# A change to a kernel

A Trainium2 kernel in raw Bass. Each change is traced through the code before it is run; then its result is given, and at the end why.

## The inputs

From the reference program:

~~~python
kernel_name = 'mk_flamingo_gated_d1_seqx_r4_828ff6'
~~~

The reference program's inputs, by name, type and shape:

~~~text
x: float32 [8, 256, 1024]
ctx_4096: float32 [8, 256, 1024]
g_xattn: float32 [1]
g_ffn: float32 [1]
L0_ffn_W: float32 [1024, 1024]
L0_ffn_b: float32 [1024]
L0_ffn_A: float32 [16, 16, 1024]
L0_ffn_B: float32 [16, 1024, 16]
L0_ffn_probs: float32 [16]
~~~

## The kernel

This version passes the check below. Parts that the changes do not touch are left out, as marked.

~~~python
from contextlib import ExitStack
import concourse.bass as bass
from concourse import mybir
F32 = mybir.dt.float32
F32R = mybir.dt.float32r
BF16 = mybir.dt.bfloat16
ALU = mybir.AluOpType
ACT = mybir.ActivationFunctionType
P = 128
BATCH, L, D = 8, 256, 1024
HALF = D // 2
UNITS = 2 * BATCH
TILES = HALF // P
KD = D // P
E, R = 16, 16
TOPK = 11
GONE = -3.0e38
EPS = 1e-5
FC, FS, NC, NS, IDENT = 0, P, 2 * P, 3 * P, 4 * P
MASK, NSIN = IDENT + P, IDENT + P + 1
CORR_C, CORR_S = NSIN + 1, NSIN + 1 + L
OUT = CORR_S + L
TABLE = OUT + 4 * L
T_FILLS = 6
XW_FILLS = 5
P1_STEPS = 4
P2_STEPS = 5
TOP_STEPS = 23
RS_STEPS = (5, 4)
FIX_STEPS = 4
RING = 4
PREPARED_PE = {(-1, "scores"): (0, 2), (-1, "end"): (2, 4), (0, "values"): (4, 8), (0, "scores"): (8, 10),
               (0, "end"): (10, 11), (1, "values"): (11, 16)}
PREPARED_ACT = {(-1, "scores"): (0, 2), (0, "softmax"): (2, 6), (0, "values"): (6, 7), (0, "scores"): (7, 9), (0, "end"): (9, 11),
                (1, "softmax"): (11, 16)}
PREPARED_DVE = {(-1, "end"): (0, 2), (0, "max"): (2, 3), (0, "replaced"): (3, 4), (0, "max again"): (4, 5),
# ... lines 37 to 39 left out
def live(v, n):
    return not isinstance(v, int) or 0 <= v < n
def some(v):
    return not isinstance(v, int) or v > 0
def most(v, n):
    return min(v, n) if isinstance(v, int) else v
def blocks(prepared, slot, place):
    return range(*prepared.get((slot, place), (0, 0))) if isinstance(slot, int) else ()
def apart(eng, turns):
    eng.sem_inc(turns, 1)
def build(nc, x, ctx_kv, v_last, g_attn, g_ffn, W, bias, A, B, probs, table, out):
    with ExitStack() as ctx:
        def sb(name, shape, dt=F32):
            return ctx.enter_context(nc.sbuf_tensor(name, shape, dt))
        def sem(name):
            return ctx.enter_context(nc.semaphore(name))
        tab = sb("tab", [P, TABLE])
        w_hi = sb("w_hi", [P, KD, D], F32R)
        w_lo = sb("w_lo", [P, KD, D], F32R)
        xr = sb("xr", [P, RING, 2, D])
        qh = sb("qh", [P, 2, HALF])
        vt = sb("vt", [P, 2, D])
        vl = sb("vl", [P, D])
        eq, oq, ev, ov = (sb(n, [P, HALF]) for n in ("eq", "oq", "ev", "ov"))
        Q = sb("Q", [P, 2, HALF])
        Q_cross = sb("Q_cross", [P, 2, HALF])
        V = sb("V", [P, 2, 4, HALF])
        Wsp = sb("Wsp", [P, 4, HALF])
        W_cross = sb("W_cross", [P, 4, HALF])
        wfold = sb("wfold", [P, 2, HALF])
        corr = sb("corr", [P, TILES, L])
        left = sb("left", [P, TILES, L])
        prob = sb("prob", [P, TILES, L])
        top = sb("top", [P, TILES, 16])
        top_rel = sb("top_rel", [P, TILES, TOPK])
# ... lines 75 to 86 left out
        g_in, g_t = sb("g_in", [P, 2]), sb("g_t", [P, 2])
        pr = sb("pr", [P, 2])
        t_ps, xw_ps, c_ps, fo_ps = (ctx.enter_context(nc.psum_tensor(n, [P, 2, 512], F32))
                                    for n in ("t_ps", "xw_ps", "c_ps", "fo_ps"))
        pB = xr[:, 3, :, :]
        A_sb = [xhat, gbias]
        spare = [xr[:, 2, :, :].rearrange("p r d -> p (r d)")
                 ] + [a[:, :, :].rearrange("p k n -> p (k n)") for a in (Wsp, W_cross)]
        W_rows = [spare[k // 2 % 3][:, k % 2 * D:(k % 2 + 1) * D] for k in range(KD)]
        ident = tab[:, IDENT:IDENT + P]
        mask = tab[:, MASK:MASK + 1]
        ld_tab, ld_x, ld_v, ld_vl, ld_g = (sem(n) for n in ("ld_tab", "ld_x", "ld_v", "ld_vl", "ld_g"))
        ld_B, ld_A, ld_probs, ld_bias = (sem(n) for n in ("ld_B", "ld_A", "ld_probs", "ld_bias"))
        ld_W = [sem(f"ld_W{k}") for k in range(KD)]
        ld_basis = sem("ld_basis")
        st_out = [sem("st_lo"), sem("st_hi")]
        g_ready, gbias_ready, basis_ready, consts_ready = (sem(n) for n in ("g_ready", "gbias_ready", "basis_ready",
                                                                           "consts_ready"))
        pB_done, prep_full, prep_sum, prep_hi, prep_lo = (sem(n) for n in ("pB_done", "prep_full", "prep_sum",
                                                                          "prep_hi", "prep_lo"))
        xw_full, xw_evac, t_full, t_evac = (sem(n) for n in ("xw_full", "xw_evac", "t_full", "t_evac"))
        ft_full, ft_hi, ft_lo, f_full, f_evac = (sem(n) for n in ("ft_full", "ft_hi", "ft_lo", "f_full", "f_evac"))
        o_full, x1_step, c_full, c_evac = (sem(n) for n in ("o_full", "x1_step", "c_full", "c_evac"))
        top_step, top_act, exp_done = (sem(n) for n in ("top_step", "top_act", "exp_done"))
        p1_step, p2_step, nyq1, nyq2, fix_step = (sem(n) for n in ("p1_step", "p2_step", "nyq1", "nyq2", "fix_step"))
# ... lines 112 to 117 left out
        def x_tile(b, r):
            return xr[:, b & (RING - 1), r, :]
        def x_half(b, r, h):
            return xr[:, b & (RING - 1), r, h * HALF:(h + 1) * HALF]
        def all_slots(eng, slot):
            for i in (-1, 0, 1):
                slot(i, 0)
                slot(i, 1)
            with eng.Fori(2, 7) as i:
                slot(i, 0)
                slot(i, 1)
            for i in (7, 8, 9):
                slot(i, 0)
                slot(i, 1)
        @block.sync
        def _(sp):
            sp.dma_start(xr[:, 0, :, :], x[0]).then_inc(ld_x, 16)
            sp.dma_start(tab[:, 0:CORR_C], table[:, 0:CORR_C]).then_inc(ld_tab, 16)
            sp.dma_start(vt[:, :, :], ctx_kv[0]).then_inc(ld_v, 16)
            sp.dma_start(g_in[:, 0:1], g_attn.partition_broadcast(P)).then_inc(ld_g, 16)
            sp.dma_start(g_in[:, 1:2], g_ffn.partition_broadcast(P)).then_inc(ld_g, 16)
            sp.dma_start(vl[:, :], v_last[0].partition_broadcast(P)).then_inc(ld_vl, 16)
            for q in range(2):
                sp.dma_start(pr[:, q:q + 1],
                             probs[q * 8:(q + 1) * 8].unsqueeze(1).broadcast_to((8, R)).unsqueeze(2)
                             ).then_inc(ld_probs, 16)
            sp.dma_start(pB, B.rearrange("(a p) o -> p a o", p=P)).then_inc(ld_B, 16)
            for q in range(2):
                sp.dma_start(A_sb[q][:, :], A.rearrange("e r d -> (e r) d")[q * P:(q + 1) * P]).then_inc(ld_A, 16)
            sp.dma_start(tab[:, CORR_C:TABLE], table[:, CORR_C:TABLE]).then_inc(ld_basis, 16)
            for k in range(6):
                sp.dma_start(W_rows[k], W[k * P:(k + 1) * P]).then_inc(ld_W[k], 16)
            sp.wait_ge(ld_x, 16)
            sp.dma_start(xr[:, 1, :, :], x[1]).then_inc(ld_x, 16)
            sp.wait_ge(kv_fold, 4)
            sp.wait_ge(ld_v, 16)
            sp.dma_start(vt[:, :, :], ctx_kv[1]).then_inc(ld_v, 16)
            for k in (6, 7):
                sp.wait_ge(prep_lo, 2 * (k - 5))
                sp.dma_start(W_rows[k], W[k * P:(k + 1) * P]).then_inc(ld_W[k], 16)
            def body(i):
                if live(i - 2, BATCH):
                    sp.wait_ge(f_evac, 2 * (i - 2) + 2)
                    apart(sp, sp_turns)
                    sp.dma_start(out[i - 2, 1], x_tile(i - 2, 1)).then_inc(st_out[1], 16)
                if live(i + 1, BATCH):
                    sp.wait_ge(fix_step, FIX_STEPS * (2 * i + 2))
                    sp.wait_ge(ld_vl, 16 * (i + 1))
                    sp.dma_start(vl[:, :], v_last[i + 1].partition_broadcast(P)).then_inc(ld_vl, 16)
                if live(i - 1, BATCH):
                    sp.wait_ge(f_evac, 2 * (i - 1) + 1)
                    apart(sp, sp_turns)
                    sp.dma_start(out[i - 1, 0], x_tile(i - 1, 0)).then_inc(st_out[0], 16)
                if live(i + 2, BATCH):
                    sp.wait_ge(kv_fold, 4 * (i + 2))
                    apart(sp, sp_turns)
                    sp.wait_ge(ld_v, 16 * (i + 2))
                    sp.dma_start(vt[:, :, :], ctx_kv[i + 2]).then_inc(ld_v, 16)
                    if not isinstance(i, int) or i >= 2:
                        for r in range(2):
                            sp.wait_ge(st_out[r], 16 * (i - 1))
                    else:
                        sp.wait_ge(prep_lo, 2 * KD)
                    sp.wait_ge(ld_x, 16 * (i + 2))
                    apart(sp, sp_turns)
                    sp.dma_start(xr[:, (i + 2) & (RING - 1), :, :], x[i + 2]).then_inc(ld_x, 16)
            body(0)
            sp.dma_start(gbias[:, :], bias.partition_broadcast(P)).then_inc(ld_bias, 16)
            body(1)
            with sp.Fori(2, 6) as i:
                body(i)
            for i in (6, 7, 8, 9):
                body(i)
            for r in range(2):
                sp.wait_ge(st_out[r], 16 * BATCH)
        @block.tensor
        def _(pe):
            mm = nc.tensor.matmul
            pe.wait_ge(ld_tab, 16)
            def prepare_weights(u, place):
                for n in blocks(PREPARED_PE, u, place):
                    k, q = n // 2, n % 2
                    cols = slice(q * HALF, (q + 1) * HALF)
                    if n == 0:
                        pe.wait_ge(ld_A, 32)
                        pe.wait_ge(pB_done, 2)
                    if n >= 2:
                        pe.wait_ge(prep_sum, n - 1)
                    for a in range(2):
                        last = mm(fo_ps[:, q, :], A_sb[a][:, k * P:(k + 1) * P], pB[:, a, cols],
                                  start=(a == 0), stop=(a == 1))
                    last.then_inc(prep_full, 1)
            def transform(v, fills):
                for k in fills:
                    c, src = ((FC, eq), (FS, oq), (FC, ev), (FS, ov), (NC, ov), (NS, ev))[k]
                    if k >= 2 or some(v):
                        pe.wait_ge(t_evac, T_FILLS * v + k - 1)
                    mm(t_ps[:, k % 2, :], tab[:, c:c + P], src[:, :], start=True, stop=True).then_inc(t_full, 1)
            def slot(i, s):
                u = 2 * i + s
                v = u - 1
                if live(v, UNITS):
# ... lines 220 to 222 left out
                    for f in range(2):
                        for t in range(TILES):
                            last = nc.tensor.transpose(xw_ps[:, f, t * P:(t + 1) * P],
                                                       prob[:, t, f * P:(f + 1) * P], ident)
                    last.then_inc(xw_full, 1)
                j = u - 3
                if live(u + 1, UNITS):
# ... lines 230 to 233 left out
                for f in range(2):
                    if live(v, UNITS):
                        for k, (c, fold) in list(enumerate(((FC, 0), (FS, 1), (NC, 1), (NS, 0))))[2 * f:2 * f + 2]:
                            pe.wait_ge(xw_evac, XW_FILLS * v + max(k, 1))
                            mm(xw_ps[:, k % 2, :], tab[:, c:c + P], wfold[:, fold, :],
                               start=True, stop=True).then_inc(xw_full, 1)
                    if live(j, UNITS):
                        if f == 0:
# ... lines 242 to 245 left out
                        for k in range(4):
                            last = nc.tensor.transpose(t_ps[:, f, k * P:(k + 1) * P],
                                                       xhat[:, (4 * f + k) * P:(4 * f + k + 1) * P], ident)
                        last.then_inc(ft_full, 1)
                if live(j, UNITS):
                    pe.wait_ge(x1_step, most(u - 1, UNITS))
# ... lines 252 to 261 left out
                    for q in range(2):
                        for k in range(KD):
                            last = mm(fo_ps[:, q, :], xT_lo[:, k, :], w_hi[:, k, q * HALF:(q + 1) * HALF],
                                      start=False, stop=(k == KD - 1))
                    last.then_inc(f_full, 1)
                prepare_weights(u, "values")
                v = u + 1
                if live(v, UNITS):
                    pe.wait_ge(kv_fold, 2 * (v + 1))
                    if live(j, UNITS):
                        pe.wait_ge(ft_lo, j + 1)
                    transform(v, (2, 3, 4, 5))
                v = u - 1
                if live(v, UNITS):
                    pe.wait_ge(p2_step, P2_STEPS * (v + 1))
                    pe.wait_ge(nyq2, v + 1)
                    if some(v):
                        pe.wait_ge(x1_step, v)
                    else:
                        pe.wait_ge(basis_ready, 1)
                        pe.wait_ge(prep_sum, 2 * KD)
                    if live(j, UNITS):
                        pe.wait_ge(f_evac, j + 1)
                    for r in range(2):
                        for k, spec in enumerate((Wsp[:, 0, :], W_cross[:, 0, :], Wsp[:, 2, :], W_cross[:, 2, :])):
                            c = OUT + k * L + r * P
                            last = mm(fo_ps[:, r, :], tab[:, c:c + P], spec, start=(k == 0), stop=(k == 3))
                    last.then_inc(o_full, 1)
                prepare_weights(u, "scores")
                v = u + 1
                if live(v, UNITS):
                    if isinstance(u, int) and u == -1:
                        pe.wait_ge(ld_basis, 16)
                    pe.wait_ge(p1_step, P1_STEPS * (v + 1))
                    pe.wait_ge(nyq1, v + 1)
                    if some(v):
                        pe.wait_ge(c_evac, 2 * v)
                    for n in range(2):
                        for t in (2 * n, 2 * n + 1):
                            ps = c_ps[:, n, (t % 2) * L:(t % 2 + 1) * L]
                            mm(ps, Q[:, 0, t * P:(t + 1) * P], tab[:, CORR_C:CORR_C + L], start=True, stop=False)
                            last = mm(ps, Q_cross[:, 0, t * P:(t + 1) * P], tab[:, CORR_S:CORR_S + L],
                                      start=False, stop=True)
                        last.then_inc(c_full, 1)
                prepare_weights(u, "end")
            all_slots(pe, slot)
        @block.scalar
        def _(act):
            def prepare_weights(u, place):
                for n in blocks(PREPARED_ACT, u, place):
                    k, q = n // 2, n % 2
                    cols = slice(q * HALF, (q + 1) * HALF)
                    act.wait_ge(prep_sum, n + 1)
                    nc.scalar.activation(w_hi[:, k, cols], W_rows[k][:, cols], ACT.Copy, scale=g_t[:, 1:2]
                                         ).then_inc(prep_hi, 1)
            def gates():
                act.wait_ge(ld_g, 32)
                nc.scalar.activation(g_t[:, :], g_in[:, :], ACT.Tanh).then_inc(g_ready, 1)
                act.preload_act_table_set("natural_log_exp_and_others")
            def gated_basis():
                act.wait_ge(g_ready, 1)
                act.wait_ge(ld_basis, 16)
                nc.scalar.activation(tab[:, OUT:OUT + 4 * L], tab[:, OUT:OUT + 4 * L], ACT.Copy,
                                     scale=g_t[:, 0:1]).then_inc(basis_ready, 1)
            def normalize(r, b, j):
                act.wait_ge(rs_step[1], RS_STEPS[1] * (b + 1))
                if some(j):
                    act.wait_ge(ft_full, 2 * j)
                apart(act, act_turns)
                nc.scalar.activation(xhat[:, :], x_tile(b, r), ACT.Identity, bias=shift[1][:, r:r + 1],
                                     scale=rstd[1][:, r:r + 1]).then_inc(xhat_done, 1)
            def copy_spectra(v, fills, h):
                for k in fills:
                    act.wait_ge(t_full, T_FILLS * v + k + 1)
                    if k == 0 and some(v):
                        act.wait_ge(c_full, 2 * v)
                    if k == 2 and some(v - 1):
                        act.wait_ge(p2_step, P2_STEPS * (v - 2) + 2)
                    dst = Q[:, k, :] if k < 2 else V[:, h, k - 2, :]
                    nc.scalar.activation(dst, t_ps[:, k % 2, :], ACT.Copy).then_inc(t_evac, 1)
            def next_rows(i):
                scrap = qh[:, :, :].bitcast(BF16)
                act.wait_ge(ld_x, 16 * (i + 2))
                if some(i + 1):
                    act.wait_ge(q_fold, 4 * (i + 1))
                    act.wait_ge(rs_step[0], RS_STEPS[0] * (i + 1))
                apart(act, act_turns)
                for r in range(2):
                    nc.scalar.activation(scrap[:, r, :], x_tile(i + 1, r), ACT.Identity,
                                         accum_out=row_sum[:, r:r + 1]).then_inc(sum_done, 1)
                act.wait_ge(rs_step[0], RS_STEPS[0] * (i + 1) + 1)
                apart(act, act_turns)
                for r in range(2):
                    nc.scalar.activation(scrap[:, r, :], x_tile(i + 1, r), ACT.Square,
                                         bias=minus_mean[:, r:r + 1],
                                         accum_out=row_sq[:, r:r + 1]).then_inc(sq_done, 1)
            def slot(i, s):
                u = 2 * i + s
                if isinstance(u, int) and u == -1:
                    gates()
                v = u - 1
                if live(v, UNITS):
                    act.wait_ge(xw_full, XW_FILLS * v + 1)
                    nc.scalar.activation(wfold[:, :, :], xw_ps[:, :, :], ACT.Copy).then_inc(xw_evac, 1)
                if s == 1 and live(i - 1, BATCH):
                    normalize(0, i - 1, 2 * (i - 1))
                if live(u + 1, UNITS):
                    copy_spectra(u + 1, (0, 1), 1 - s)
                def copy_weight_spectra(fills):
                    for k in fills:
                        act.wait_ge(xw_full, XW_FILLS * v + k + 2)
                        if k == 0 and some(v):
                            act.wait_ge(o_full, v)
                        elif k == 0:
                            act.wait_ge(prep_lo, 8)
                        nc.scalar.activation(Wsp[:, k, :], xw_ps[:, k % 2, :], ACT.Copy).then_inc(xw_evac, 1)
                j = u - 3
                for f in range(2):
                    if live(v, UNITS):
                        copy_weight_spectra((2 * f, 2 * f + 1))
                    if live(j, UNITS):
                        act.wait_ge(ft_full, 2 * j + f + 1)
                        nc.scalar.activation(xT_hi[:, 4 * f:4 * f + 4, :],
                                             t_ps[:, f, :].rearrange("p (k n) -> p k n", k=4),
                                             ACT.Copy).then_inc(ft_hi, 1)
                prepare_weights(u, "softmax")
                if live(u, UNITS):
                    act.wait_ge(top_step, TOP_STEPS * u + 13)
                    nc.scalar.activation(top_exp[:, :, :], top_rel[:, :, :], ACT.Exp).then_inc(top_act, 1)
                    act.wait_ge(top_step, TOP_STEPS * u + 19)
                    nc.scalar.activation(log_sum[:, :], top_sum[:, :], ACT.Ln).then_inc(top_act, 1)
                    act.wait_ge(top_step, TOP_STEPS * u + 20)
                    for t in range(TILES):
                        nc.scalar.activation(prob[:, t, :], corr[:, t, :], ACT.Exp,
                                             bias=exp_bias[:, t:t + 1]).then_inc(exp_done, 1)
                early = not live(j, UNITS) and u != -2
                if s == 0 and live(i + 1, BATCH) and not early:
                    next_rows(i)
                prepare_weights(u, "values")
                v = u + 1
                if live(v, UNITS):
                    copy_spectra(v, (2, 3, 4, 5), 1 - s)
                if s == 0 and live(i + 1, BATCH) and early:
                    next_rows(i)
                if isinstance(u, int) and u == -1:
                    gated_basis()
                w = u + 2
                if live(w, UNITS):
                    act.wait_ge(rs_step[0], RS_STEPS[0] * (i + 2))
                    if some(w):
                        act.wait_ge(q_fold, 2 * w)
                    apart(act, act_turns)
                    for r in range(2):
                        nc.scalar.activation(qh[:, r, :], x_half(i + 1, r, s), ACT.Identity,
                                             bias=shift[0][:, r:r + 1],
                                             scale=rstd[0][:, r:r + 1]).then_inc(qhat_done, 1)
                prepare_weights(u, "scores")
                v = u + 1
                if live(v, UNITS):
                    for n in range(2):
                        act.wait_ge(c_full, 2 * v + n + 1)
                        nc.scalar.activation(corr[:, 2 * n:2 * n + 2, :],
                                             c_ps[:, n, :].rearrange("p (t l) -> p t l", t=2),
                                             ACT.Copy).then_inc(c_evac, 1)
                prepare_weights(u, "end")
                if s == 1 and live(i - 1, BATCH):
# ... lines 428 to 430 left out
        def _(dve):
            tt = nc.vector.tensor_tensor
            stt = nc.vector.scalar_tensor_tensor
            def expert_weights():
                dve.wait_ge(ld_probs, 32)
                dve.wait_ge(ld_B, 16)
                for a in range(2):
                    tt(pB[:, a, :], pB[:, a, :], pr[:, a:a + 1].broadcast_to((P, D)), ALU.mult
                       ).then_inc(pB_done, 1)
            def prepare_weights(u, place):
                for n in blocks(PREPARED_DVE, u, place):
                    k, q = n // 2, n % 2
                    rows = W_rows[k][:, q * HALF:(q + 1) * HALF]
                    dve.wait_ge(ld_W[k], 16)
                    dve.wait_ge(prep_full, n + 1)
                    tt(rows, fo_ps[:, q, :], rows, ALU.add).then_inc(prep_sum, 1)
                    for m in ([n - 1] if n >= 1 else []) + ([n] if n == 2 * KD - 1 else []):
                        k, q = m // 2, m % 2
                        cols = slice(q * HALF, (q + 1) * HALF)
                        dve.wait_ge(prep_hi, m + 1)
                        stt(out=w_lo[:, k, cols], in0=W_rows[k][:, cols], scalar=g_t[:, 1:2],
                            in1=w_hi[:, k, cols].bitcast(F32), op0=ALU.mult, op1=ALU.subtract).then_inc(prep_lo, 1)
            def layer_stats(b, h):
                if h == 0 and some(b):
# ... lines 455 to 465 left out
            def slot(i, s):
# ... lines 467 to 508 left out
                    def pairs(a):
                        return a.rearrange("p (g c) n -> p g c n", g=2)
# ... lines 511 to 522 left out
                if live(v, UNITS):
                    dve.wait_ge(p2_step, p2 + 1)
                    tt(Wsp[:, :, :], V[:, h, :, :], Wsp[:, :, :], ALU.mult).then_inc(p2_step, 1)
                    tt(W_cross[:, 0::2, :], W_cross[:, 0::2, :], W_cross[:, 1::2, :], ALU.subtract
                       ).then_inc(p2_step, 1)
                    dve.wait_ge(p2_step, p2 + 2)
                    stt(out=Wsp[:, 0, :], in0=Wsp[:, 1, :], scalar=mask, in1=Wsp[:, 0, :], op0=ALU.mult,
                        op1=ALU.add).then_inc(p2_step, 1)
                    tt(Wsp[:, 2, :], Wsp[:, 2, :], Wsp[:, 3, :], ALU.add).then_inc(p2_step, 1)
                if live(u, UNITS):
                    dve.wait_ge(exp_done, TILES * (u + 1))
                    stt(out=left[:, :, :], in0=left[:, :, :], scalar=0.95 * GONE, in1=prob[:, :, :],
                        op0=ALU.is_le, op1=ALU.mult).then_inc(top_step, 1)
                    dve.wait_ge(top_step, base + 21)
                    for f, op in enumerate((ALU.add, ALU.subtract)):
# ... lines 538 to 547 left out
                if live(v, UNITS):
                    p1 = P1_STEPS * v
                    K = V[:, h, 0:2, :]
                    if isinstance(u, int) and u == -1:
                        dve.wait_ge(ld_tab, 16)
                    dve.wait_ge(t_evac, T_FILLS * v + 4)
                    if some(v):
                        dve.wait_ge(c_full, 2 * v)
                    tt(Q_cross[:, :, :], Q[:, :, :], K[:, ::-1, :], ALU.mult).then_inc(p1_step, 1)
                    dve.wait_ge(p1_step, p1 + 1)
                    tt(Q[:, :, :], Q[:, :, :], K, ALU.mult).then_inc(p1_step, 1)
                    tt(Q_cross[:, 0, :], Q_cross[:, 0, :], Q_cross[:, 1, :], ALU.subtract).then_inc(p1_step, 1)
                    dve.wait_ge(p1_step, p1 + 2)
                    stt(out=Q[:, 0, :], in0=Q[:, 1, :], scalar=mask, in1=Q[:, 0, :], op0=ALU.mult, op1=ALU.add
                        ).then_inc(p1_step, 1)
                prepare_weights(u, "scores")
                w = u + 2
                if live(w, UNITS):
                    if some(w):
                        dve.wait_ge(t_full, T_FILLS * w)
                    dve.wait_ge(ld_v, 16 * (i + 2))
                    kv = [vt[:, r, s * HALF:(s + 1) * HALF] for r in range(2)]
                    tt(ev[:, :], kv[0], kv[1], ALU.add).then_inc(kv_fold, 1)
                    tt(ov[:, :], kv[0], kv[1], ALU.subtract).then_inc(kv_fold, 1)
                if isinstance(u, int) and u == -2:
                    expert_weights()
                prepare_weights(u, "end")
                v = u - 1
                if live(v, UNITS):
                    b = i - 1 if s == 0 else i
                    dve.wait_ge(o_full, v + 1)
                    rows = xr[:, b & (RING - 1), :, h * HALF:(h + 1) * HALF]
                    tt(rows, rows, fo_ps[:, :, :], ALU.add).then_inc(x1_step, 1)
                    dve.wait_ge(x1_step, v + 1)
                    layer_stats(b, h)
            all_slots(dve, slot)
        @block.gpsimd
        def _(pool):
            ptt = nc.gpsimd.tensor_tensor
            for c, value in enumerate((-0.5, EPS, -1.0, float(L), 1.0 / D, -1.0 / D, 1.0)):
                nc.gpsimd.memset(consts[:, c, :], value).then_inc(consts_ready, 1)
            pool.wait_ge(consts_ready, 7)
            one_row = consts[0:1, 6, 0:1].broadcast_to((1, HALF))
            minus_half, eps, minus_one, steps, one_dth, minus_dth = (consts[:, c, :] for c in range(6))
            def query_scales(b):
                step, done = rs_step[0], RS_STEPS[0] * b
                pool.wait_ge(sum_done, 2 * (b + 1))
                ptt(minus_mean[:, :], row_sum[:, :], minus_dth, ALU.mult).then_inc(step, 1)
                pool.wait_ge(sq_done, 2 * (b + 1))
                ptt(var_eps[0][:, :], row_sq[:, :], one_dth, ALU.mult).then_inc(step, 1)
                pool.wait_ge(step, done + 2)
                ptt(var_eps[0][:, :], var_eps[0][:, :], eps, ALU.add).then_inc(step, 1)
                pool.wait_ge(step, done + 3)
                ptt(rstd[0][:, :], var_eps[0][:, :], minus_half, ALU.pow).then_inc(step, 1)
                pool.wait_ge(step, done + 4)
                ptt(shift[0][:, :], minus_mean[:, :], rstd[0][:, :], ALU.mult).then_inc(step, 1)
            def row_scales(b):
                step, done = rs_step[1], RS_STEPS[1] * b
                pool.wait_ge(mv_done, 2 * (b + 1))
                ptt(var_eps[1][:, :], mv[:, :, 1], eps, ALU.add).then_inc(step, 1)
                pool.wait_ge(step, done + 1)
                ptt(rstd[1][:, :], var_eps[1][:, :], minus_half, ALU.pow).then_inc(step, 1)
                pool.wait_ge(step, done + 2)
                ptt(shift[1][:, :], mv[:, :, 0], rstd[1][:, :], ALU.mult).then_inc(step, 1)
                pool.wait_ge(step, done + 3)
                ptt(shift[1][:, :], shift[1][:, :], minus_one, ALU.mult).then_inc(step, 1)
            def gated_bias(b, r, j):
                pool.wait_ge(xhat_done, j + 1)
                ptt(x_tile(b, r), x_tile(b, r), gbias[:, :], ALU.add).then_inc(gb_added, 1)
            def slot(i, s):
                u = 2 * i + s
                if s == 1 and live(i - 1, BATCH):
                    if isinstance(i, int) and i == 1:
                        pool.wait_ge(ld_bias, 16)
                        pool.wait_ge(g_ready, 1)
                        ptt(gbias[:, :], gbias[:, :], g_t[:, 1:2].broadcast_to((P, D)), ALU.mult
                            ).then_inc(gbias_ready, 1)
                        pool.wait_ge(gbias_ready, 1)
                    gated_bias(i - 1, 0, 2 * (i - 1))
                v = u - 1
                if live(v, UNITS):
                    pool.wait_ge(p2_step, P2_STEPS * (v + 1))
                    ptt(W_cross[0:1, 0, :], Wsp[0:1, 1, :], one_row, ALU.mult).then_inc(nyq2, 1)
                if s == 0 and live(i + 1, BATCH):
                    if some(i + 1):
                        pool.wait_ge(qhat_done, 4 * (i + 1))
                    query_scales(i + 1)
                v = u + 1
                if live(v, UNITS):
                    pool.wait_ge(p1_step, P1_STEPS * (v + 1))
                    ptt(Q_cross[0:1, 0, :], Q[0:1, 1, :], one_row, ALU.mult).then_inc(nyq1, 1)
                w = u + 2
                if live(w, UNITS):
                    if some(w):
                        pool.wait_ge(t_full, T_FILLS * (w - 1) + 2)
                    pool.wait_ge(qhat_done, 2 * (w + 1))
                    ptt(eq[:, :], qh[:, 0, :], qh[:, 1, :], ALU.add).then_inc(q_fold, 1)
                    ptt(oq[:, :], qh[:, 0, :], qh[:, 1, :], ALU.subtract).then_inc(q_fold, 1)
                if s == 0 and live(i - 1, BATCH):
                    if some(i - 1):
                        pool.wait_ge(xhat_done, 2 * (i - 1))
                    row_scales(i - 1)
                v = u + 1
                if live(v, UNITS):
                    h = 1 - s
                    b = i if s == 0 else i + 1
                    cols = slice(h * HALF, (h + 1) * HALF)
                    fix = FIX_STEPS * v
                    pool.wait_ge(ld_vl, 16 * (b + 1))
                    ptt(vl[0:1, cols], vl[0:1, cols], steps[0:1, 0:1].broadcast_to((1, HALF)), ALU.mult
                        ).then_inc(fix_step, 1)
                    pool.wait_ge(fix_step, fix + 1)
                    ptt(V[0:1, h, 0, :], V[0:1, h, 0, :], vl[0:1, cols], ALU.add).then_inc(fix_step, 1)
                    pool.wait_ge(fix_step, fix + 2)
                    ptt(vl[:, cols], vl[:, cols], tab[:, NSIN:NSIN + 1].broadcast_to((P, HALF)), ALU.mult
                        ).then_inc(fix_step, 1)
                    pool.wait_ge(fix_step, fix + 3)
                    pool.wait_ge(t_evac, T_FILLS * (v + 1))
                    ptt(V[:, h, 3, :], V[:, h, 3, :], vl[:, cols], ALU.add).then_inc(fix_step, 1)
                if s == 1 and live(i - 1, BATCH):
                    gated_bias(i - 1, 1, 2 * (i - 1) + 1)
            all_slots(pool, slot)
def constants():
    import numpy as np
    f = np.arange(P)
    n = f + 0.5
    sine_f = f.copy()
    sine_f[0] = P
    odd = (2 * f + 1) * np.pi / L
    t = np.arange(L)
    rows = np.concatenate([t[:P], t[:P - 1:-1]])
    cos, sin = 2 * np.cos(2 * np.pi * np.outer(f, t) / L), -2 * np.sin(2 * np.pi * np.outer(f, t) / L)
    cos[0], sin[0] = 1.0, (-1.0) ** t
    scale = 1.0 / L
    parts = [
        np.cos(2 * np.pi * np.outer(n, f) / L), np.sin(2 * np.pi * np.outer(n, sine_f) / L),
        np.cos(np.outer(n, odd)), np.sin(np.outer(n, odd)),
        np.eye(P), (f > 0)[:, None], (-1.0 / np.sin(odd / 2) / np.where(f == 0, L, 1))[:, None],
        cos * scale, sin * scale,
        cos[:, rows] * scale / 2, sin[:, rows] * scale / 2,
        np.cos(np.outer(odd, rows)) * scale, -np.sin(np.outer(odd, rows)) * scale,
    ]
    return np.ascontiguousarray(np.concatenate(parts, axis=1).astype(np.float32))
def kernel(**inputs):
    import numpy as np
    import concourse.bacc as bacc
    from concourse.bass_utils import run_bass_kernel_spmd
    def paired(a):
        return np.ascontiguousarray(np.stack([a[:, :P], a[:, :P - 1:-1]], axis=2))
    data = {k: np.asarray(v) for k, v in inputs.items()}
    arrays = {
        "x": paired(data["x"]), "ctx": paired(data["ctx_4096"]),
        "v_last": np.ascontiguousarray(data["ctx_4096"][:, L - 1, :]),
        "g_xattn": data["g_xattn"], "g_ffn": data["g_ffn"], "W": data["L0_ffn_W"].T, "b": data["L0_ffn_b"],
        "A": data["L0_ffn_A"],
        "B": data["L0_ffn_B"].transpose(0, 2, 1).reshape(E * R, D), "probs": data["L0_ffn_probs"], "table": constants(),
    }
    arrays = {f"in_{k}": np.ascontiguousarray(v) for k, v in arrays.items()}
    nc = bacc.Bacc("TRN2", target_bir_lowering=False, num_devices=1)
    args = [nc.dram_tensor(k, v.shape, mybir.dt.from_np(v.dtype), kind="ExternalInput").ap()
            for k, v in arrays.items()]
    out = nc.dram_tensor("out", (BATCH, 2, P, D), F32, kind="ExternalOutput").ap()
    build(nc, *args, out)
    r = run_bass_kernel_spmd(nc, [arrays], core_ids=[0])
    got = r.results[0]["out"]
    return np.concatenate([got[:, 0], got[:, 1, ::-1]], axis=1)
~~~

## The check

Each version is built for the chip and then run in the instruction-level simulator with its race detector on. The run must end, and the outputs must be finite and agree with the reference within bounds. A version can fail by a data race, a semaphore race, a deadlock, NaN or inf, wrong values, a read of memory that it has not written, or a refusal by the build. The simulator fills memory that was never written with NaN and refuses most reads of bytes that still belong to an earlier tile.

## Change 1, to the kernel above

~~~diff
--- before.py
+++ after.py
@@ -18,9 +18,9 @@
 EPS = 1e-5
 FC, FS, NC, NS, IDENT = 0, P, 2 * P, 3 * P, 4 * P
 MASK, NSIN = IDENT + P, IDENT + P + 1
-CORR_C, CORR_S = NSIN + 1, NSIN + 1 + L
-OUT = CORR_S + L
-TABLE = OUT + 4 * L
+TABLE = NSIN + 1
+CORR, OUT = 0, 2 * L
+INVERSE = OUT + 4 * L
 T_FILLS = 6
 XW_FILLS = 5
 P1_STEPS = 4
@@ -47,13 +47,18 @@
     return range(*prepared.get((slot, place), (0, 0))) if isinstance(slot, int) else ()
 def apart(eng, turns):
     eng.sem_inc(turns, 1)
-def build(nc, x, ctx_kv, v_last, g_attn, g_ffn, W, bias, A, B, probs, table, out):
+def build(nc, x, ctx_kv, v_last, g_attn, g_ffn, W, bias, A, B, probs, table, inverse, out):
     with ExitStack() as ctx:
         def sb(name, shape, dt=F32):
             return ctx.enter_context(nc.sbuf_tensor(name, shape, dt))
         def sem(name):
             return ctx.enter_context(nc.semaphore(name))
+        def whole_and_split(name, shape):
+            with nc.sbuf_tensor(name, shape, F32) as whole:
+                pass
+            return whole, sb(f"{name}_r", shape, F32R)
         tab = sb("tab", [P, TABLE])
+        inv_hi, inv_lo = sb("inv_hi", [P, INVERSE], F32R), sb("inv_lo", [P, INVERSE], F32R)
         w_hi = sb("w_hi", [P, KD, D], F32R)
         w_lo = sb("w_lo", [P, KD, D], F32R)
         xr = sb("xr", [P, RING, 2, D])
@@ -61,11 +66,11 @@
         vt = sb("vt", [P, 2, D])
         vl = sb("vl", [P, D])
         eq, oq, ev, ov = (sb(n, [P, HALF]) for n in ("eq", "oq", "ev", "ov"))
-        Q = sb("Q", [P, 2, HALF])
-        Q_cross = sb("Q_cross", [P, 2, HALF])
+        QX, QX_r = whole_and_split("QX", [P, 4, HALF])
+        WX, WX_r = whole_and_split("WX", [P, 8, HALF])
+        Q, Q_cross = QX[:, 0:2, :], QX[:, 2:4, :]
+        Wsp, W_cross = WX[:, 0:4, :], WX[:, 4:8, :]
         V = sb("V", [P, 2, 4, HALF])
-        Wsp = sb("Wsp", [P, 4, HALF])
-        W_cross = sb("W_cross", [P, 4, HALF])
         wfold = sb("wfold", [P, 2, HALF])
         corr = sb("corr", [P, TILES, L])
         left = sb("left", [P, TILES, L])
@@ -91,17 +96,19 @@
         pB = xr[:, 3, :, :]
         A_sb = [xhat, gbias]
         spare = [xr[:, 2, :, :].rearrange("p r d -> p (r d)")
-                 ] + [a[:, :, :].rearrange("p k n -> p (k n)") for a in (Wsp, W_cross)]
+                 ] + [WX[:, 4 * a:4 * a + 4, :].rearrange("p k n -> p (k n)") for a in range(2)]
+        inv_corr = corr[:, 0:2, :].rearrange("p t l -> p (t l)")
+        inv_out = prob[:, :, :].rearrange("p t l -> p (t l)")
         W_rows = [spare[k // 2 % 3][:, k % 2 * D:(k % 2 + 1) * D] for k in range(KD)]
         ident = tab[:, IDENT:IDENT + P]
         mask = tab[:, MASK:MASK + 1]
         ld_tab, ld_x, ld_v, ld_vl, ld_g = (sem(n) for n in ("ld_tab", "ld_x", "ld_v", "ld_vl", "ld_g"))
         ld_B, ld_A, ld_probs, ld_bias = (sem(n) for n in ("ld_B", "ld_A", "ld_probs", "ld_bias"))
         ld_W = [sem(f"ld_W{k}") for k in range(KD)]
-        ld_basis = sem("ld_basis")
+        ld_inv, inv_hi_done, inv_lo_done = (sem(n) for n in ("ld_inv", "inv_hi_done", "inv_lo_done"))
+        cs_hi, cs_lo, os_hi, os_lo = (sem(n) for n in ("cs_hi", "cs_lo", "os_hi", "os_lo"))
         st_out = [sem("st_lo"), sem("st_hi")]
-        g_ready, gbias_ready, basis_ready, consts_ready = (sem(n) for n in ("g_ready", "gbias_ready", "basis_ready",
-                                                                           "consts_ready"))
+        g_ready, gbias_ready, consts_ready = (sem(n) for n in ("g_ready", "gbias_ready", "consts_ready"))
         pB_done, prep_full, prep_sum, prep_hi, prep_lo = (sem(n) for n in ("pB_done", "prep_full", "prep_sum",
                                                                           "prep_hi", "prep_lo"))
         xw_full, xw_evac, t_full, t_evac = (sem(n) for n in ("xw_full", "xw_evac", "t_full", "t_evac"))
@@ -132,7 +139,7 @@
         @block.sync
         def _(sp):
             sp.dma_start(xr[:, 0, :, :], x[0]).then_inc(ld_x, 16)
-            sp.dma_start(tab[:, 0:CORR_C], table[:, 0:CORR_C]).then_inc(ld_tab, 16)
+            sp.dma_start(tab[:, :], table).then_inc(ld_tab, 16)
             sp.dma_start(vt[:, :, :], ctx_kv[0]).then_inc(ld_v, 16)
             sp.dma_start(g_in[:, 0:1], g_attn.partition_broadcast(P)).then_inc(ld_g, 16)
             sp.dma_start(g_in[:, 1:2], g_ffn.partition_broadcast(P)).then_inc(ld_g, 16)
@@ -144,7 +151,8 @@
             sp.dma_start(pB, B.rearrange("(a p) o -> p a o", p=P)).then_inc(ld_B, 16)
             for q in range(2):
                 sp.dma_start(A_sb[q][:, :], A.rearrange("e r d -> (e r) d")[q * P:(q + 1) * P]).then_inc(ld_A, 16)
-            sp.dma_start(tab[:, CORR_C:TABLE], table[:, CORR_C:TABLE]).then_inc(ld_basis, 16)
+            sp.dma_start(inv_corr, inverse[:, CORR:OUT]).then_inc(ld_inv, 16)
+            sp.dma_start(inv_out, inverse[:, OUT:INVERSE]).then_inc(ld_inv, 16)
             for k in range(6):
                 sp.dma_start(W_rows[k], W[k * P:(k + 1) * P]).then_inc(ld_W[k], 16)
             sp.wait_ge(ld_x, 16)
@@ -273,35 +281,48 @@
                     transform(v, (2, 3, 4, 5))
                 v = u - 1
                 if live(v, UNITS):
-                    pe.wait_ge(p2_step, P2_STEPS * (v + 1))
-                    pe.wait_ge(nyq2, v + 1)
+                    pe.wait_ge(os_hi, 2 * (v + 1))
                     if some(v):
                         pe.wait_ge(x1_step, v)
                     else:
-                        pe.wait_ge(basis_ready, 1)
+                        pe.wait_ge(inv_hi_done, 2)
+                        pe.wait_ge(inv_lo_done, 2)
                         pe.wait_ge(prep_sum, 2 * KD)
                     if live(j, UNITS):
                         pe.wait_ge(f_evac, j + 1)
+                    planes = (0, 4, 2, 6)
                     for r in range(2):
-                        for k, spec in enumerate((Wsp[:, 0, :], W_cross[:, 0, :], Wsp[:, 2, :], W_cross[:, 2, :])):
+                        for k, plane in enumerate(planes):
                             c = OUT + k * L + r * P
-                            last = mm(fo_ps[:, r, :], tab[:, c:c + P], spec, start=(k == 0), stop=(k == 3))
+                            for basis in (inv_hi, inv_lo):
+                                mm(fo_ps[:, r, :], basis[:, c:c + P], WX_r[:, plane + 1, :],
+                                   start=(k == 0 and basis is inv_hi), stop=False)
+                    pe.wait_ge(os_lo, 2 * (v + 1))
+                    for r in range(2):
+                        for k, plane in enumerate(planes):
+                            c = OUT + k * L + r * P
+                            last = mm(fo_ps[:, r, :], inv_hi[:, c:c + P], WX_r[:, plane, :],
+                                      start=False, stop=(k == 3))
                     last.then_inc(o_full, 1)
                 prepare_weights(u, "scores")
                 v = u + 1
                 if live(v, UNITS):
                     if isinstance(u, int) and u == -1:
-                        pe.wait_ge(ld_basis, 16)
-                    pe.wait_ge(p1_step, P1_STEPS * (v + 1))
-                    pe.wait_ge(nyq1, v + 1)
+                        pe.wait_ge(inv_hi_done, 1)
+                        pe.wait_ge(inv_lo_done, 1)
+                    pe.wait_ge(cs_lo, v + 1)
                     if some(v):
                         pe.wait_ge(c_evac, 2 * v)
                     for n in range(2):
                         for t in (2 * n, 2 * n + 1):
                             ps = c_ps[:, n, (t % 2) * L:(t % 2 + 1) * L]
-                            mm(ps, Q[:, 0, t * P:(t + 1) * P], tab[:, CORR_C:CORR_C + L], start=True, stop=False)
-                            last = mm(ps, Q_cross[:, 0, t * P:(t + 1) * P], tab[:, CORR_S:CORR_S + L],
-                                      start=False, stop=True)
+                            cols = slice(t * P, (t + 1) * P)
+                            for part in range(2):
+                                basis = slice(CORR + part * L, CORR + (part + 1) * L)
+                                hi, lo = QX_r[:, 2 * part + 1, cols], QX_r[:, 2 * part, cols]
+                                mm(ps, hi, inv_hi[:, basis], start=(part == 0), stop=False)
+                                mm(ps, hi, inv_lo[:, basis], start=False, stop=False)
+                                last = mm(ps, lo, inv_hi[:, basis], start=False, stop=(part == 1))
                         last.then_inc(c_full, 1)
                 prepare_weights(u, "end")
             all_slots(pe, slot)
@@ -318,11 +339,12 @@
                 act.wait_ge(ld_g, 32)
                 nc.scalar.activation(g_t[:, :], g_in[:, :], ACT.Tanh).then_inc(g_ready, 1)
                 act.preload_act_table_set("natural_log_exp_and_others")
-            def gated_basis():
+            def inverse_table():
+                act.wait_ge(ld_inv, 32)
+                nc.scalar.activation(inv_hi[:, CORR:OUT], inv_corr, ACT.Copy).then_inc(inv_hi_done, 1)
                 act.wait_ge(g_ready, 1)
-                act.wait_ge(ld_basis, 16)
-                nc.scalar.activation(tab[:, OUT:OUT + 4 * L], tab[:, OUT:OUT + 4 * L], ACT.Copy,
-                                     scale=g_t[:, 0:1]).then_inc(basis_ready, 1)
+                nc.scalar.activation(inv_hi[:, OUT:INVERSE], inv_out, ACT.Copy, scale=g_t[:, 0:1]
+                                     ).then_inc(inv_hi_done, 1)
             def normalize(r, b, j):
                 act.wait_ge(rs_step[1], RS_STEPS[1] * (b + 1))
                 if some(j):
@@ -359,6 +381,7 @@
                 u = 2 * i + s
                 if isinstance(u, int) and u == -1:
                     gates()
+                    inverse_table()
                 v = u - 1
                 if live(v, UNITS):
                     act.wait_ge(xw_full, XW_FILLS * v + 1)
@@ -394,6 +417,12 @@
                     for t in range(TILES):
                         nc.scalar.activation(prob[:, t, :], corr[:, t, :], ACT.Exp,
                                              bias=exp_bias[:, t:t + 1]).then_inc(exp_done, 1)
+                v = u - 1
+                if live(v, UNITS):
+                    act.wait_ge(nyq2, v + 1)
+                    for a in range(2):
+                        nc.scalar.activation(WX_r[:, 4 * a + 1:4 * a + 4:2, :], WX[:, 4 * a:4 * a + 4:2, :], ACT.Copy
+                                             ).then_inc(os_hi, 1)
                 early = not live(j, UNITS) and u != -2
                 if s == 0 and live(i + 1, BATCH) and not early:
                     next_rows(i)
@@ -403,8 +432,6 @@
                     copy_spectra(v, (2, 3, 4, 5), 1 - s)
                 if s == 0 and live(i + 1, BATCH) and early:
                     next_rows(i)
-                if isinstance(u, int) and u == -1:
-                    gated_basis()
                 w = u + 2
                 if live(w, UNITS):
                     act.wait_ge(rs_step[0], RS_STEPS[0] * (i + 2))
@@ -418,6 +445,10 @@
                 prepare_weights(u, "scores")
                 v = u + 1
                 if live(v, UNITS):
+                    act.wait_ge(p1_step, P1_STEPS * (v + 1))
+                    nc.scalar.activation(Q_cross[0:1, 0, :], Q[0:1, 1, :], ACT.Copy).then_inc(nyq1, 1)
+                    act.wait_ge(nyq1, v + 1)
+                    nc.scalar.activation(QX_r[:, 1::2, :], QX[:, 0::2, :], ACT.Copy).then_inc(cs_hi, 1)
                     for n in range(2):
                         act.wait_ge(c_full, 2 * v + n + 1)
                         nc.scalar.activation(corr[:, 2 * n:2 * n + 2, :],
@@ -571,6 +602,18 @@
                     tt(ov[:, :], kv[0], kv[1], ALU.subtract).then_inc(kv_fold, 1)
                 if isinstance(u, int) and u == -2:
                     expert_weights()
+                v = u + 1
+                if live(v, UNITS):
+                    if isinstance(u, int) and u == -1:
+                        dve.wait_ge(inv_hi_done, 2)
+                        tt(inv_lo[:, CORR:OUT], inv_corr, inv_hi[:, CORR:OUT].bitcast(F32), ALU.subtract
+                           ).then_inc(inv_lo_done, 1)
+                        stt(out=inv_lo[:, OUT:INVERSE], in0=inv_out, scalar=g_t[:, 0:1],
+                            in1=inv_hi[:, OUT:INVERSE].bitcast(F32), op0=ALU.mult, op1=ALU.subtract
+                            ).then_inc(inv_lo_done, 1)
+                    dve.wait_ge(cs_hi, v + 1)
+                    tt(QX_r[:, 0::2, :], QX[:, 0::2, :], QX_r[:, 1::2, :].bitcast(F32), ALU.subtract
+                       ).then_inc(cs_lo, 1)
                 prepare_weights(u, "end")
                 v = u - 1
                 if live(v, UNITS):
@@ -628,14 +671,14 @@
                 if live(v, UNITS):
                     pool.wait_ge(p2_step, P2_STEPS * (v + 1))
                     ptt(W_cross[0:1, 0, :], Wsp[0:1, 1, :], one_row, ALU.mult).then_inc(nyq2, 1)
+                    for a in range(2):
+                        pool.wait_ge(os_hi, 2 * v + a + 1)
+                        ptt(WX_r[:, 4 * a:4 * a + 4:2, :], WX[:, 4 * a:4 * a + 4:2, :],
+                            WX_r[:, 4 * a + 1:4 * a + 4:2, :].bitcast(F32), ALU.subtract).then_inc(os_lo, 1)
                 if s == 0 and live(i + 1, BATCH):
                     if some(i + 1):
                         pool.wait_ge(qhat_done, 4 * (i + 1))
                     query_scales(i + 1)
-                v = u + 1
-                if live(v, UNITS):
-                    pool.wait_ge(p1_step, P1_STEPS * (v + 1))
-                    ptt(Q_cross[0:1, 0, :], Q[0:1, 1, :], one_row, ALU.mult).then_inc(nyq1, 1)
                 w = u + 2
                 if live(w, UNITS):
                     if some(w):
@@ -679,15 +722,17 @@
     cos, sin = 2 * np.cos(2 * np.pi * np.outer(f, t) / L), -2 * np.sin(2 * np.pi * np.outer(f, t) / L)
     cos[0], sin[0] = 1.0, (-1.0) ** t
     scale = 1.0 / L
-    parts = [
+    forward = [
         np.cos(2 * np.pi * np.outer(n, f) / L), np.sin(2 * np.pi * np.outer(n, sine_f) / L),
         np.cos(np.outer(n, odd)), np.sin(np.outer(n, odd)),
         np.eye(P), (f > 0)[:, None], (-1.0 / np.sin(odd / 2) / np.where(f == 0, L, 1))[:, None],
+    ]
+    inverse = [
         cos * scale, sin * scale,
         cos[:, rows] * scale / 2, sin[:, rows] * scale / 2,
         np.cos(np.outer(odd, rows)) * scale, -np.sin(np.outer(odd, rows)) * scale,
     ]
-    return np.ascontiguousarray(np.concatenate(parts, axis=1).astype(np.float32))
+    return [np.concatenate(t, axis=1).astype(np.float32) for t in (forward, inverse)]
 def kernel(**inputs):
     import numpy as np
     import concourse.bacc as bacc
@@ -695,12 +740,14 @@
     def paired(a):
         return np.ascontiguousarray(np.stack([a[:, :P], a[:, :P - 1:-1]], axis=2))
     data = {k: np.asarray(v) for k, v in inputs.items()}
+    forward, inverse = constants()
     arrays = {
         "x": paired(data["x"]), "ctx": paired(data["ctx_4096"]),
         "v_last": np.ascontiguousarray(data["ctx_4096"][:, L - 1, :]),
         "g_xattn": data["g_xattn"], "g_ffn": data["g_ffn"], "W": data["L0_ffn_W"].T, "b": data["L0_ffn_b"],
         "A": data["L0_ffn_A"],
-        "B": data["L0_ffn_B"].transpose(0, 2, 1).reshape(E * R, D), "probs": data["L0_ffn_probs"], "table": constants(),
+        "B": data["L0_ffn_B"].transpose(0, 2, 1).reshape(E * R, D), "probs": data["L0_ffn_probs"], "table": forward,
+        "inverse": inverse,
     }
     arrays = {f"in_{k}": np.ascontiguousarray(v) for k, v in arrays.items()}
     nc = bacc.Bacc("TRN2", target_bir_lowering=False, num_devices=1)
~~~

### Trace

1. The diff, in order.
 - Constants: `TABLE` shrinks; `CORR`, `OUT`, `INVERSE` index a second table.
 - `whole_and_split` names the same bytes as F32 (`QX`, `WX`) and F32R (`QX_r`, `WX_r`). `inv_hi` and `inv_lo` are new. `Q`, `Q_cross`, `Wsp`, `W_cross` become views.
 - `inv_corr` and `inv_out` are staged in `corr` and `prob`. New semaphores: `ld_inv`, `inv_hi_done`, `inv_lo_done`, `cs_hi`, `cs_lo`, `os_hi`, `os_lo`.
 - SP: one load of `tab`, two of the inverse table.
 - PE: three-product split matmuls into `fo_ps` and `c_ps`.
 - ACT: `inverse_table`, `os_hi` copies, the Nyquist copy (`nyq1`), `cs_hi`.
 - DVE: `inv_lo`, then `cs_lo`, between `expert_weights` and `prepare_weights(u, "end")`.
 - Pool: `os_lo` added, `nyq1` removed.
 - Host: two tables.

2. Planes. `QX` has planes 0, 1 (`Q`) and 2, 3 (`Q_cross`). `QX_r[:, 1::2]` takes planes 1 and 3 from `QX[:, 0::2]`, planes 0 and 2; the low parts go back in place. PE reads `2 * part + 1` as hi and `2 * part` as lo: 1, 0, then 3, 2. For `WX`, a=0 fills 1, 3 from 0, 2 and a=1 fills 5, 7 from 4, 6; PE uses planes 0, 4, 2, 6 and each plus one. The indices agree. Every matmul on these planes pairs F32R with F32R, and those bytes are last written through an F32R output.

3. Is the staging safe? `inv_corr` is 2·256 columns and `inv_out` 4·256, matching the slices. ACT waits `ld_inv` 32 over two DMAs of 16, the full count. `corr` is first overwritten after `c_full` 1, which follows PE's `inv_lo_done` 1, after DVE's read of `inv_corr`. `prob` is first written in u=0 after `top_step` 20. DVE's read of `inv_out` precedes `cs_lo` 1 on the same strict FIFO, and PE, `c_full` and the scores follow that. `g_t` is read by DVE after `inv_hi_done` 2, itself after `g_ready`. No overlap appears.

4. PSUM groups. `fo_ps[:, r, :]` is 512 fp32, one 2 KiB bank, so leaving both r groups open while waiting for `os_lo` leaves each bank's bits alone. In `c_ps`, two 256-column groups share a bank, but the first finishes all six products before the second's `start=True`. The Trainium skill's PSUM page says that flag clears bits, not data, so the finished sum stays.

5. Output split at u=1, v=0. Pool waits `p2_step` 5, writes row 0 of plane 4 and raises `nyq2` to 1. ACT waits `nyq2` 1 and raises `os_hi` to 1, 2. Pool waits `os_hi` 1 and 2 and raises `os_lo` to 2. PE waits `os_hi` 2, then `os_lo` 2. At v=1 the targets are 4. The next `Wsp` write waits for `o_full` v. Does ACT's softmax before `os_hi` need something Pool now delays? The printed Pool code gives nothing to top-k; DVE's hidden top-k lines (left out) are not judged.

6. Score split, first trip: slot(-1, 1), so u=-1 and v=0, all Python integers. ACT's order near the end is `prepare_weights(u, "scores")`, then `act.wait_ge(p1_step, P1_STEPS * (v + 1))`, the Nyquist copy, `nyq1` 1, then the copy that raises `cs_hi` to 1. DVE's order is the p1 steps (`p1_step` 4), `prepare_weights(u, "scores")`, the `kv_fold` pair, `inv_lo`, `dve.wait_ge(cs_hi, v + 1)`, the `cs_lo` subtraction, `prepare_weights(u, "end")`.

7. Does the weight preparation cross that new wait? The maps are unchanged. `PREPARED_ACT` has `(-1, "scores"): (0, 2)`, so ACT runs n=0 and n=1 there, beginning with `act.wait_ge(prep_sum, n + 1)`, that is `prep_sum` 1. The only printed increment of `prep_sum` is DVE's `tt(rows, fo_ps[:, q, :], rows, ALU.add).then_inc(prep_sum, 1)`. `PREPARED_DVE` begins `(-1, "end"): (0, 2)`, and `(0, "max")` carries on from 2. Blocks 0 and 1 therefore belong to DVE's "end" place of u=-1.

8. Following the values. ACT stops at `prep_sum` ≥ 1 with `prep_sum` = 0. DVE stops at `cs_hi` ≥ 1 with `cs_hi` = 0. ACT raises `cs_hi` only after its `prep_sum` waits; DVE raises `prep_sum` only after its `cs_hi` wait. Can something else break the cycle? PE ran its own `(-1, "scores")` blocks 0 and 1 before the scores, so `prep_full` can reach 2, but that only satisfies a wait DVE never reaches. Each engine executes its stream in order, so neither increment can move ahead. In the unchanged kernel DVE's "end" had no `cs_hi` wait ahead of it, so ACT's wait was met.

9. Do the others stop too? PE waits `cs_lo` 1, which DVE never raises, and `c_full` stays 0. Pool continues until a later `p1`- or `xw`-derived wait. SP stops in time at a wait on `f_evac` or `prep_lo`. Nothing depends on timing: the cycle stands on every schedule. A same-shaped crossing may exist at u=0, where ACT's "scores" blocks 7 and 8 precede `cs_hi`, but DVE's rest of the map is left out and is not needed.

10. Could a refusal come first? Growth is 6144 bytes per partition (12288 for the two inverse copies, less 6144 from `tab`). Printed buffers come to about 195000 bytes; with `xhat`, `gbias`, `xT_hi`, `xT_lo` at 4096 each (shapes read off their uses) that is about 211400, under the limit of about 208 KiB, though small hidden buffers keep the total from being formed. Operand checks: Pool's new operands are all in SBUF, none in PSUM; DVE's two-input subtractions start at partition 0 on both sides, so no quadrant mismatch arises.

11. Weighing. The tight space total and the use of `QX` after its scope closes are possible but unshown faults. The ACT/DVE cycle in slot u=-1 is certain from printed lines and is met before any output exists. The forecast is a deadlock: ACT waiting for `prep_sum` 1, DVE for `cs_hi` 1.

Verdict before the run: it deadlocks (chance of passing: 3 in 100).

### Result

The version failed with a data race.

~~~text
RaceCondition: Single-core race (core 0)
WRITE(V) without proper synchronization with prior op READ(V) which is DVE instruction #5, but this WRITE is only synchronized with DVE instructions through #2.
Prior Instruction I-2304 : DVE TensorTensor wait:S[t_evac]>=4 out=[dt.float32@QX_set+1024:[[2048, 128], [1, 1024]]] in=[dt.float32@QX_set:[[2048, 128], [1, 1024]], dt.float32@V_set+512:[[4096, 128], [-512, 2], [1, 512]]] op=AluOpType.mult  update:S[p1_step]++1
Current Instruction I-3162 :  PL TensorTensor wait:S[fix_step]>=1 out=[dt.float32@V_set:[[4096, 1], [1, 512]]] in=[dt.float32@V_set:[[4096, 1], [1, 512]], dt.float32@vl_set:[[1024, 1], [1, 512]]] op=AluOpType.add  update:S[fix_step]++1
~~~

## Trying a fix

The message sets Pool's write of `V[0:1, 0, 0, :]`, waiting only for `fix_step` 1, against DVE's first `Q_cross` product, which reads `V` planes 1 and 0 and raises `p1_step` to 1. Pool is ordered through DVE #2; the read is #5. Deleting Pool's `nyq1` block also deleted `pool.wait_ge(p1_step, P1_STEPS * (v + 1))`, which had ordered the correction after both K products. `ld_vl` and `fix_step` cannot replace it. A repair has to restore that wait at its old place, without the copy. Behind it lies the cycle of steps 6 to 8: ACT at `prep_sum` 1, DVE at `cs_hi` 1. ACT must raise `cs_hi` before blocks 0 and 1. Block 8 likely crosses alike at u=0, while block 7 keeps its place for DVE's left-out schedule.

~~~diff
--- before.py
+++ after.py
@@ -32,5 +32,6 @@
 PREPARED_PE = {(-1, "scores"): (0, 2), (-1, "end"): (2, 4), (0, "values"): (4, 8), (0, "scores"): (8, 10),
                (0, "end"): (10, 11), (1, "values"): (11, 16)}
-PREPARED_ACT = {(-1, "scores"): (0, 2), (0, "softmax"): (2, 6), (0, "values"): (6, 7), (0, "scores"): (7, 9), (0, "end"): (9, 11),
+PREPARED_ACT = {(-1, "split"): (0, 2), (0, "softmax"): (2, 6), (0, "values"): (6, 7), (0, "scores"): (7, 8),
+                (0, "split"): (8, 9), (0, "end"): (9, 11),
                 (1, "softmax"): (11, 16)}
 PREPARED_DVE = {(-1, "end"): (0, 2), (0, "max"): (2, 3), (0, "replaced"): (3, 4), (0, "max again"): (4, 5),
@@ -450,4 +451,5 @@
                     act.wait_ge(nyq1, v + 1)
                     nc.scalar.activation(QX_r[:, 1::2, :], QX[:, 0::2, :], ACT.Copy).then_inc(cs_hi, 1)
+                    prepare_weights(u, "split")
                     for n in range(2):
                         act.wait_ge(c_full, 2 * v + n + 1)
@@ -680,4 +682,7 @@
                         pool.wait_ge(qhat_done, 4 * (i + 1))
                     query_scales(i + 1)
+                v = u + 1
+                if live(v, UNITS):
+                    pool.wait_ge(p1_step, P1_STEPS * (v + 1))
                 w = u + 2
                 if live(w, UNITS):
~~~

At v=0 Pool waits for `p1_step` 4, past both reads of `V`; DVE's `ld_tab` wait again covers Pool's `NSIN` read. ACT now raises `cs_hi` to 1 before `prep_sum` 1, so DVE reaches blocks 0 and 1. Counts and space stay the same. The main risk is DVE's left-out preparation map around block 8 and block 10 at u=0; another lost ordering or a semaphore race could also have been hidden. The printed orders favour a pass. Chance of passing: 72 in 100.

The patched version passed the check.

The run confirms that the three hunks together pass; the patched version was not run on a chip, and no hunk was tested alone. The patch cures the race. "has to restore that wait at its old place" is too strong: a later place before the add into `V` serves too, and the old one also holds back `q_fold` and `row_scales`. "ACT must raise `cs_hi` before blocks 0 and 1" is false: DVE could run them before its `cs_hi` wait. Splitting off block 8 guessed at left-out lines.

## Why change 1 failed

A wait orders everything behind it on its engine, not only the instruction it was written for. Before the change, the wait ahead of Pool's `nyq1` copy also kept the fix behind DVE's reads of `V`. What remains does not: the `qhat_done` wait puts Pool behind ACT's copies into `V`, not behind DVE's products. The second product, `tt(Q[:, :, :], Q[:, :, :], K, ALU.mult)`, was as unguarded as the first.

A chip could be harmed: the Trainium skill's architecture page says that engines run in parallel and that unsynchronised access to the same memory is a real hazard. An early add would put L times `v_last` into row 0 of the keys.

The trace in hindsight. Step 1 recorded "Pool: os_lo added, nyq1 removed", but no later step asked what the deleted `p1_step` wait had ordered. Step 9 then had Pool run to "a later `p1`- or `xw`-derived wait". By the printed code it passes the add into `V` and stops in u=0, at `sum_done` 4, which the blocked ACT does not raise. Reading on from the removed lines to Pool's next access of `V` would have shown the race.

The cycle in steps 6 to 8 is supported by the code, and the patched version lacks it: its `"split"` place puts ACT's blocks 0, 1 and 8 behind the `cs_hi` copy. Whether the failing version hangs there was not run, because the race stopped it. Step 11 took the cycle for the first failure, but DVE's products come before its `cs_hi` wait and Pool's add before Pool's stop, so the race is met first.

To carry over. When work moves from one engine to another and its wait goes with it, list every later access on the old engine that the wait also ordered, and check that each is still ordered, by what remains or by a new wait. A deadlock found on paper is not the first failure if an unordered pair runs before the engines block.
